# A change to a kernel

A Trainium2 kernel in raw Bass. Each change is traced through the code before it is run; then its result is given, and at the end why.

## The inputs

From the reference program:

~~~python
kernel_name = 'mk_macaron_d4_jaxref_r8_278f67'
~~~

The reference program's inputs, by name, type and shape:

~~~text
L0_attn_x: float32 [1, 2048, 128]
L0_attn_Wq: float32 [128, 1024]
L0_attn_Wk: float32 [128, 256]
L0_attn_Wv: float32 [128, 256]
L0_attn_Wconv: float32 [1536, 4]
L0_attn_Wa: float32 [128, 16]
L0_attn_Walpha: float32 [128, 16]
L0_attn_Wb: float32 [128, 4]
L0_attn_A_log: float32 [16]
L0_attn_dt_bias: float32 [16]
L0_attn_norm_w: float32 [64]
L0_attn_Wo: float32 [1024, 128]
L0_ffn_router_w: float32 [8, 128]
L0_ffn_router_b: float32 [8]
L0_ffn_expert_w: float32 [8, 128, 128]
L0_ffn_expert_b: float32 [8, 128]
L1_attn_W_in: float32 [128, 384]
L1_attn_b_in: float32 [384]
L1_attn_W_out: float32 [128, 128]
L1_attn_b_out: float32 [128]
L1_ffn_rw1: float32 [128, 128]
L1_ffn_rb1: float32 [128]
L1_ffn_rw2: float32 [128, 8]
L1_ffn_rb2: float32 [8]
L1_ffn_we1: float32 [8, 128, 512]
L1_ffn_be1: float32 [8, 512]
L1_ffn_we2: float32 [8, 512, 128]
L1_ffn_be2: float32 [8, 128]
L2_attn_guidance_trajectories: float32 [64, 128]
L2_ffn_router_gate: float32 [8, 128]
L2_ffn_w_gate: float32 [8, 512, 128]
L2_ffn_router_up: float32 [8, 128]
L2_ffn_w_up: float32 [8, 512, 128]
L2_ffn_router_down: float32 [8, 512]
L2_ffn_w_down: float32 [8, 128, 512]
L3_attn_a: float32 [128]
L3_attn_b: float32 [128]
L3_attn_w_out: float32 [128, 128]
L3_attn_b_out: float32 [128]
L3_ffn_router_w: float32 [128, 16]
L3_ffn_wg_r: float32 [16, 128, 32]
L3_ffn_wu_r: float32 [16, 128, 32]
L3_ffn_wd_r: float32 [16, 32, 128]
L3_ffn_wg_s: float32 [2, 128, 64]
L3_ffn_wu_s: float32 [2, 128, 64]
L3_ffn_wd_s: float32 [2, 64, 128]
~~~

## The kernel

This version passes the check below. Parts that the changes do not touch are left out, as marked.

~~~python
import numpy as np
import concourse.bass as bass
from concourse import mybir
from contextlib import ExitStack
F32 = mybir.dt.float32
BF16 = mybir.dt.bfloat16
ACT = mybir.ActivationFunctionType
ALU = mybir.AluOpType
AX = mybir.AxisListType
P = 128
D = 128
T = 2048
TB = 512
NB = T // TB
# ... lines 15 to 20 left out
SLOT_TILES = 2 * TPB + EXPERTS - 1
# ... lines 22 to 25 left out
        self.sem, self.start = sem, LEAD
    def at(self, n):
        return n + (self.start + 1)
class Later:
    def __init__(self, counter, by):
        self.counter, self.by, self.sem = counter, by, counter.sem
    def at(self, n):
        return self.counter.at(n + self.by)
class Kit:
# ... lines 35 to 46 left out
        self.bank = [psum[:, b * TB:(b + 1) * TB] for b in range(8)]
        self.two_banks = [psum[:, b * TB:(b + 2) * TB] for b in (0, 2, 4, 6)]
        self.row_pair = [psum[:, b * TB:(b + 2) * TB] for b in (0, 6)]
    def sbuf(self, name, shape, dtype=F32):
        return self.stack.enter_context(self.nc.sbuf_tensor(name, shape, dtype))
# ... lines 52 to 72 left out
class Norm:
    def __init__(self, k, st, xn, ring=None, variance_bank=1, early=False, later=0, centre_bank=0, ln="ln", copied_later=0, apart=False):
        self.k, self.xn, self.ring, self.early, self.apart = k, xn, ring, early, apart
# ... lines 76 to 83 left out
        self.normed = Later(k.counter(ln + "_normed"), later)
# ... lines 85 to 114 left out
    def act_deviation(self, act, n):
        act.wait_ge(self.variance.sem, self.variance.at(n))
        act.activation(self.sd[:, :], self.bank1[:, 0:P], ACT.Sqrt,
                       bias=self.k.ln_eps[:, :]).then_inc(self.deviation.sem, 1)
# ... lines 119 to 135 left out
class Route:
    def __init__(self, k, st, name, experts, routers, topk, denominator, rows, bias=None, later=0, bank=1, by_dma=False):
        self.k, self.E, self.R, self.topk, self.denominator, self.bias = k, experts, routers, topk, denominator, bias
        self.rows, self.bank1 = rows, k.bank[bank]
        W = self.W = experts * routers
# ... lines 141 to 149 left out
        self.sum = st(name + "_sum", [P, 2, G])
# ... lines 151 to 153 left out
        self.parts = None if by_dma else k.parts[name]
# ... lines 155 to 160 left out
        for i, (router, tokens) in enumerate(layers):
# ... lines 162 to 240 left out
    def dve_weigh_one(self, dve, expo, chosen):
        W, total, comb, rest = self.W, self.sum[:, 1, :], self.comb[:, :, :], self.rest[:, :, :]
        parts = [self.parts[:, :, part * W:(part + 1) * W] for part in range(3)]
# ... lines 244 to 280 left out
    def __init__(self, k, bias, later=0):
        self.k, self.d, self.bias, self.bank1, self.logT = k, k.desk, bias, k.bank[1], k.logT["route"]
# ... lines 283 to 343 left out
        for part, sign in ((0, -0.5), (1, 0.5)):
# ... lines 345 to 393 left out
class LinearDispatch:
    def __init__(self, k, later=0, bank=1):
# ... lines 396 to 458 left out
        for part, sign in ((0, -0.5), (1, 0.5)):
# ... lines 460 to 505 left out
    def row(self, n, r, i, j):
        at = (i * TPB + j) * ROUTERS + r
# ... lines 508 to 518 left out
class LinearDesk:
    def __init__(self, k, region):
        E, G, W = EXPERTS, TPB * ROUTERS, ROUTERS * EXPERTS
# ... lines 522 to 534 left out
        self.row = s("row", [P, NB, 2 * G], mybir.dt.uint32)
# ... lines 536 to 549 left out
        self.row = t("row", [P, NB, 2 * TPB], mybir.dt.uint32)
        self.tokens = t("tokens", [P, 2, TPB, D])
class Leftover:
    def __init__(self, k, gather, mix, turn, add, added, passed):
        self.k, self.gather, self.mix, self.turn, self.add, self.added, self.passed = k, gather, mix, turn, add, added, passed
    def wait(self, eng):
        eng.wait_ge(self.added.sem, self.added.at(NB - 1))
class WideWeights:
# ... lines 558 to 560 left out
        self.row_of = {("wide_route", n): self.first_row + n for n in range(NB)}
        self.here = k.counter("spread")
    def keep(self, sp, route, name, n):
        row = self.row_of[name, n]
# ... lines 565 to 571 left out
    def bring_block(self, sp, n):
        if n > 0:
            self.wait_block(sp, n - 1)
        row = self.row_of["wide_route", n]
        rows = self.k.row_store[row:row + 1, :, :].rearrange("i (c g) t -> i g c t", g=4)
# ... lines 577 to 579 left out
class Ahead:
    def __init__(self, k, st, stage, w, loaded, xn=None, banks=(1,), later=NB, norm_later=NB, centre_bank=0, bank=1, copied_later=0,
# ... lines 582 to 586 left out
        self.xn = k.xn if xn is None else xn
        self.token_bank = k.bank[token_bank]
        self.norm = Norm(k, st, self.xn, variance_bank=banks[0], later=norm_later, early=(stage in ("A1", "L1", "L2")),
                         centre_bank=centre_bank, copied_later=copied_later)
        self.second = Norm(k, st, self.xn, variance_bank=banks[1], later=norm_later, centre_bank=centre_bank if apart is None else apart,
                           early=(stage in ("L1", "L2")), copied_later=copied_later, apart=apart is not None) if len(banks) > 1 else None
# ... lines 593 to 690 left out
        for rows in k.slot_rows + k.linear_rows[0] + k.linear_rows[1]:
# ... lines 692 to 697 left out
        rows, a, b = self.where[name]
# ... lines 699 to 702 left out
        for part in range(3):
# ... lines 704 to 756 left out
        xn = k.xn
        rows = k.rows
        scaled = st("scaled", [P, 3, TB])
        norm = Norm(k, st, xn, variance_bank=5)
# ... lines 761 to 919 left out
def sorted_silu_ffn(k, w, loads=(), begun=None, follows=None, leave=False):
    nc, C = k.nc, 4
    TILES, RING, LAST, AHEAD = SLOT_TILES, 6, NB * SLOT_TILES - 1, 2
    HIDDEN = (0, 3, 4)
    with ExitStack() as s:
        st = lambda name, shape, dt=F32: s.enter_context(nc.sbuf_tensor(k.fresh(name), shape, dt))
        xn, d = k.xn, k.desk
# ... lines 927 to 933 left out
        norm = Norm(k, st, xn, early=True, centre_bank=5)
# ... lines 935 to 940 left out
        pre, hid = k.counter("hidden_pre"), k.counter("hidden_done")
# ... lines 942 to 948 left out
        early, linear = ahead and ahead.stage == "A1", ahead and ahead.stage == "L2"
# ... lines 950 to 1169 left out
        def _(act):
            def prepare(n, step):
# ... lines 1172 to 1175 left out
                elif step == "hidden":
                    act.wait_ge(r_pre.sem, r_pre.at(n))
                    act.activation(router_hidden[:, :], k.bank[1][:, :], ACT.Silu, bias=w["rb1"]).then_inc(r_hid.sem, 1)
# ... lines 1179 to 1190 left out
            def hidden_of(g):
                act.wait_ge(pre.sem, pre.at(g))
                act.wait_ge(y_ready.sem, y_ready.at(g - 3))
                for c in range(C):
                    act.activation(hidden[:, g % 3, c, :], k.bank[HIDDEN[g % 3]][:, c * P:(c + 1) * P], ACT.Silu,
                                   bias=ring[g % RING][:, C * P + c:C * P + c + 1]).then_inc(hid.sem, 1)
# ... lines 1197 to 1309 left out
def sorted_linear_ffn(k, w, loads=(), begun=None, follows=None, left=None):
    nc, C, HALVES, RING = k.nc, 4, 2 * TPB, 6
    TILES = ROUTERS * SLOT_TILES
# ... lines 1313 to 1315 left out
    with ExitStack() as s:
        st = lambda name, shape, dt=F32: s.enter_context(nc.sbuf_tensor(k.fresh(name), shape, dt))
        xn, d = k.xn, k.linear_desk
# ... lines 1319 to 1322 left out
        norm = Norm(k, st, xn, early=True, apart=True)
# ... lines 1324 to 1327 left out
        made, evicted = k.counter("lin_made"), k.counter("lin_evicted")
# ... lines 1329 to 1398 left out
        def _(pool):
            def at_tile(n, m):
                pool.wait_ge(made.sem, made.at(n * TILES + m))
# ... lines 1402 to 1408 left out
            def gather(n, when):
                step = 0
                for j, r in ((j, r) for j in range(TPB) for r in range(ROUTERS)):
# ... lines 1412 to 1417 left out
                    for i in range(2):
                        when(step)
                        step += 1
                        pool.indirect_dma_start(back[:, j % 2, 2 * r + i, :], None, k.linear_y[r][n % 2][:, :],
                                                route.row(n, r, i, j)).then_inc(gathered[j % 2].sem, 16)
# ... lines 1423 to 1436 left out
        def _(pe):
# ... lines 1438 to 1452 left out
            def expand(n, m):
# ... lines 1454 to 1465 left out
                pe.matmul(k.bank[bank_of(n, m)][:, :], turned[:, q % 2, t % 4, :],
                          w["up" if r else "gate"][:, bass.ds(experts[r][t] * TB, TB)], start=True, stop=True).then_inc(made.sem, 1)
# ... lines 1468 to 1499 left out
            def route_block(n, step):
                if n == NB:
                    return
                if step == 0:
                    pe.wait_ge(norm.normed.sem, norm.normed.at(n))
# ... lines 1505 to 1540 left out
            def down(n, q):
# ... lines 1542 to 1552 left out
                else:
                    into = [m for m in range(TILES) if bank_of(n + 1, m) == bank]
                    if into:
                        pe.wait_ge(evicted.sem, evicted.at((n + 1) * TILES + into[-1]))
# ... lines 1557 to 1560 left out
            def down_logits(n):
                if n == NB - 2 and ahead:
                    pe.wait_ge(ahead.second.normed.sem, ahead.second.normed.at(1))
# ... lines 1564 to 1611 left out
        def _(act):
# ... lines 1613 to 1617 left out
            def evict(n, m):
                i = n * TILES + m
                act.wait_ge(made.sem, made.at(i))
# ... lines 1621 to 1806 left out
def shared_routed_ffn(k, w, loads=(), begun=None, follows=None):
    nc, C = k.nc, 4
    C1 = C + 1
    with ExitStack() as s:
        st = lambda name, shape, dt=F32: s.enter_context(nc.sbuf_tensor(k.fresh(name), shape, dt))
        local = Carve(k.wide_tiles)
        xn = k.xn
# ... lines 1814 to 1816 left out
        norm = Norm(k, st, xn, variance_bank=7)
# ... lines 1818 to 1834 left out
        def normed(i, step):
# ... lines 1836 to 1847 left out
        def _(pe):
            def logits(n):
                pe.wait_ge(norm.normed.sem, norm.normed.at(n))
# ... lines 1851 to 1982 left out
        norm = Norm(k, st, driven, variance_bank=5)
# ... lines 1984 to 2059 left out
def window_attention(k, w, follows=None):
    nc, G, NT = k.nc, 64, T // P
    V = P + G
    with ExitStack() as s:
        st = Carve(k.big_upper)
        xn = st("xn", [P, NT, V])
        parts = st("parts", [P, NT, V + 1])
# ... lines 2067 to 2089 left out
        def two_banks(b, at=0):
# ... lines 2091 to 2093 left out
        def of(t, b):
# ... lines 2095 to 2185 left out
        def _(act):
# ... lines 2187 to 2189 left out
            def deviate(b):
# ... lines 2191 to 2195 left out
                act.activation(of(rstd, b), of(var, b), ACT.Sqrt, scale=1.0 / D, bias=k.ln_eps[:, :]).then_inc(deviation.sem, 1)
            def magnitude(b):
# ... lines 2198 to 2202 left out
                act.activation(of(mag, b), of(mag_sq, b), ACT.Sqrt).then_inc(mag_ready.sem, 1)
# ... lines 2204 to 2225 left out
            act.activation(parts[:, :, V:V + 1].rearrange("p t o -> p (t o)"), mag[:, :], ACT.Tanh, scale=2.0).then_inc(weight_ready.sem, 1)
# ... lines 2227 to 2245 left out
        def _(dve):
# ... lines 2247 to 2267 left out
            def keep_parts(b):
                dve.wait_ge(diffed.sem, diffed.at(b))
                dve.tensor_copy(parts[:, b * TPB:(b + 1) * TPB, 0:V], two_banks(b, 2)[:, :, 0:V]).then_inc(parts_ready.sem, 1)
            def values(b):
                for t in range(TPB):
                    i = tile(b, t)
                    dve.tensor_scalar(parts[:, i, 0:P], parts[:, i, 0:P], weight[:, i:i + 1], None, ALU.mult)
                dve.wait_ge(exped.sem, exped.at(b))
                dve.reciprocal(of(total, b), of(total, b))
                dve.drain()
                dve.scalar_tensor_tensor(of(blend, b), of(total, b), 0.4, parts[:, b * TPB:(b + 1) * TPB, V], ALU.mult, ALU.mult)
                dve.drain()
                for t in range(TPB):
                    i = tile(b, t)
                    last = dve.tensor_scalar(parts[:, i, P:V], parts[:, i, P:V], blend[:, i:i + 1], None, ALU.mult)
                last.then_inc(values_ready.sem, 1)
            def invert_sums(b):
# ... lines 2285 to 2287 left out
                dve.reciprocal(of(wsum, b), of(wsum, b)).then_inc(sum_ready.sem, 1)
# ... lines 2289 to 2336 left out
def softmax_attention(k, w, scratch, follows=None):
    nc = k.nc
    HEADS, HD, GH = 16, 8, 4
    GROUPS, KT, QB = HEADS // GH, T // P, NB
    STEPS = GROUPS * QB
    SCALE = HD ** -0.5
# ... lines 2343 to 2348 stand in the diff
    q_parts, k_parts, row_parts, inverse_rows = scratch
    with ExitStack() as s:
        st = lambda name, shape, dt=F32: s.enter_context(nc.sbuf_tensor(k.fresh(name), shape, dt))
        xn = k.xn[:, :]
        q_ops = k.big_low[:, 0:8192].bitcast(BF16).rearrange("p (b q h t) -> p b q h t", b=2, q=QB, h=GH)
        group_cols = KT * GH * 32
        as_group = lambda t: t.rearrange("p (t h m) -> p t h m", h=GH, m=32)
        v_group = [as_group(xn), as_group(k.big_low[:, 8192:8192 + group_cols])]
        k_ops = st("k_ops", [P, 2, GH, T], BF16)
        row_k = [k.big_tail[:, b * (T // 2):(b + 1) * (T // 2)].bitcast(BF16) for b in range(2)]
        row_q = [k.first[:, b * (T // 2):(b + 1) * (T // 2)].bitcast(BF16) for b in range(2)]
        v_all = [t[:, :].bitcast(F32).rearrange("p (t c) -> p t c", c=P) for t in (k.rows, k.down_rows)]
        row_of = ((row_k[0], 0), (row_q[0], 1))
# ... lines 2362 to 2368 stand in the diff
        highest = low("highest", [P, 2, GH * TPB, 4])
        neg_max = low("neg_max", [P, GH * TPB])
        max_rest = low("max_rest", [P, GH * TPB])
        max_parts = low("max_parts", [P, P], BF16)
        max_rows = low("max_rows", [3 * GH * TPB, P], BF16)
# ... lines 2374 to 2381 stand in the diff
                 "ones_made", "inverse_kept",
                 "neg_made", "row_pre", "row_out", "row_made", "queries_loaded", "sums_packed")
        (pre, out, split, v_pre, v_out, v_ready, max_loaded, row_scores, row_max, max_split,
         max_turned, max_out, scores, expd, summed, sums_out, sums_dealt, inverted, inverse_back, normalised, y_ready,
         x_done, ones_made, inverse_kept, neg_made, row_pre, row_out, row_made, queries_loaded, packed) = (k.counter(x) for x in names)
        kept, loaded, rows_loaded = ([k.counter(f"{x}_{b}") for b in range(2)] for x in ("qk_kept", "operands_loaded", "rows_loaded"))
        def dma(counter, n):
            return n * 16 + counter.start
# ... lines 2390 to 2397 stand in the diff
        RING_OF = TILES_OF + 1
        TURN_SLOT = GH * (TURN_AT + 1)
        def ring_at(i, m):
            return i * RING_OF + m + (1 if m >= TURN_SLOT and i + 1 < STEPS else 0)
        def ring_bank(at):
            return k.bank[2 + at % 3]
        def wait_ring(eng, at):
# ... lines 2405 to 2410 left out
            else:
                eng.wait_ge(expd.sem, expd.at(i * TILES_OF + slot - (1 if slot > TURN_SLOT and i + 1 < STEPS else 0)))
        ahead = follows(k, Carve(k.big_low[:, 0:8 * TB]), later=0, banks=(1, 6), apart=6, token_bank=0, copied_later=NB) if follows else None
        def load_row_queries(eng, g):
            for h in range(GH):
                for qp in range(2):
                    for kp in range(2):
                        at = 32 * h + 16 * qp + 8 * kp
                        eng.dma_start(row_q[g % 2][at:at + 8, :], row_parts[qp, :, g * GH + h, :]).then_inc(rows_loaded[g % 2].sem, 16)
        with nc.Block() as block:
            @block.sync
            def _(sp):
                def store_parts(n, j):
                    sp.wait_ge(split.sem, split.at(2 * n + j))
                    for part in range(3):
                        src = parts[:, n % 2, j, part, :]
                        if j == 0:
                            sp.dma_start(q_parts[part, :, n, :, :].rearrange("d h t -> h d t"), src).then_inc(kept[n % 2].sem, 16)
# ... lines 2429 to 2431 left out
                        else:
                            sp.dma_start(k_parts[part, :, :, n * TB:(n + 1) * TB].rearrange("d h t -> h d t"),
                                         src).then_inc(kept[n % 2].sem, 16)
                def load_row_keys(g):
                    if g > 1:
                        sp.wait_ge(row_scores.sem, row_scores.at(PAIRS_OF * (g - 1) * QB - 1))
                    for h in range(GH):
                        for qp in range(2):
                            at = 32 * h + 16 * qp
# ... lines 2441 to 2446 stand in the diff
                    for qp in parts:
                        r = qp * 3 * HD
# ... lines 2449 to 2451 left out
                        sp.dma_start(k_ops[r:r + 3 * HD, g % 2, :, :].rearrange("d h t -> d (h t)"),
                                     k_parts[:, :, heads, :].rearrange("k d h t -> (k d) (h t)")).then_inc(loaded[g % 2].sem, 16)
                def load_first_keys(n):
                    sp.wait_ge(kept[n % 2].sem, dma(kept[n % 2], (n // 2 + 1) * STORES))
                    if n == 0:
                        sp.wait_ge(ones_made.sem, ones_made.at(0))
# ... lines 2458 to 2473 left out
                def deal_sums(i):
# ... lines 2475 to 2477 left out
                    sp.dma_start(inverse[:, :], sums[HD:P:32, i % 2, :]).then_inc(sums_dealt.sem, 16)
# ... lines 2479 to 2487 left out
                def pack_sums(i):
                    g, qb = divmod(i, QB)
                    sp.wait_ge(normalised.sem, normalised.at(i))
                    for h in range(GH):
                        at = HD * (g * GH + h)
                        sp.dma_start(attn[at:at + HD, qb * TB:(qb + 1) * TB], sums[32 * h:32 * h + HD, i % 2, :]).then_inc(packed.sem, 16)
# ... lines 2494 to 2516 left out
            def _(pool):
                def split_operand(n, j):
                    pool.wait_ge(out.sem, out.at(2 * n + j))
                    part = lambda p: parts[:, n % 2, j, p, :]
# ... lines 2521 to 2526 left out
                def split_max(i):
                    n = GH * TPB
                    pool.wait_ge(neg_made.sem, neg_made.at(i))
# ... lines 2530 to 2539 left out
                def values(g):
                    if g > 1:
                        pool.wait_ge(summed.sem, summed.at((g - 1) * QB * KT - 1))
                    bias = w["v_bias"][:, g * 32:(g + 1) * 32].rearrange("p (h d) -> p h d", d=HD)
                    for half in range(2):
                        at = slice(half * KT // 2, (half + 1) * KT // 2)
                        last = pool.tensor_tensor(v_group[g % 2][:, at, :, 0:HD],
                                                  v_all[half][:, :, g * 32:(g + 1) * 32].rearrange("p t (h d) -> p t h d", d=HD),
                                                  bias.unsqueeze(1).to_broadcast([P, KT // 2, GH, HD]), ALU.add)
                    last.then_inc(v_ready.sem, 1)
# ... lines 2550 to 2558 stand in the diff
                for n in range(NB):
                    for j in range(2):
# ... lines 2561 to 2565 left out
                for g in range(2):
                    pool.memset(v_group[g][:, :, :, HD:HD + 1], 1.0)
                pool.drain()
# ... lines 2569 to 2574 stand in the diff
                        values(i // QB + 1)
                    if i > 0:
                        normalise(i - 1)
                    if i + 1 < STEPS:
                        split_max(i + 1)
                if ahead:
# ... lines 2581 to 2604 stand in the diff
                                           start=True, stop=True)
                        mm.then_inc(v_pre.sem, 1)
                def row_pair(m):
                    i, hp, qt, kb = pair_at(m)
                    g = i // QB
# ... lines 2610 to 2616 stand in the diff
                        pe.wait_ge(rows_loaded[g % 2].sem, dma(rows_loaded[g % 2], ROW_OPERANDS * ((g + 1) // 2)))
                    if m > 1:
                        pe.wait_ge(row_max.sem, row_max.at(m - 2))
                    for h in (2 * hp, 2 * hp + 1):
                        rows = slice(32 * h, 32 * h + 32)
                        at = i % QB * TB + qt * P
                        mm = pe.matmul(k.row_pair[hp][:, (h % 2) * TB:(h % 2 + 1) * TB], row_q[g % 2][rows, at:at + P],
                                       row_k[g % 2][rows, kb * TB:(kb + 1) * TB], start=True, stop=True)
                    mm.then_inc(row_scores.sem, 1)
                def turn_max(i):
                    pe.wait_ge(max_split.sem, max_split.at(i))
                    if i == 0:
                        pe.wait_ge(row_max.sem, row_max.at(PAIRS_OF - 1))
                        into = k.bank[6]
                    else:
                        at = (i - 1) * RING_OF + TURN_SLOT
                        wait_ring(pe, at)
                        into = ring_bank(at)
                    pe.transpose(into[:, 0:P // 2].bitcast(BF16), max_parts[:, :],
                                 k.ident_bf[:, :]).then_inc(max_turned.sem, 1)
                def score(i, m):
                    g, kt, h = i // QB, m // GH, m % GH
# ... lines 2639 to 2649 left out
                def sum_values(i, kt):
                    g = i // QB
                    pe.wait_ge(expd.sem, expd.at(i * TILES_OF + (kt * GH + GH - 1)))
# ... lines 2653 to 2659 left out
                def turn_last():
                    pe.wait_ge(sums_out.sem, sums_out.at(STEPS - 1))
# ... lines 2662 to 2664 left out
                    pe.wait_ge(inverted.sem, inverted.at(STEPS - 1))
# ... lines 2666 to 2674 left out
                def project_last():
                    others = (GROUPS - 1) * GH * HD
                    pe.wait_ge(packed.sem, dma(packed, GH * (STEPS - 1)))
                    pe.wait_ge(x_done.sem, x_done.at(QB - 2))
                    pe.matmul(k.bank[7][:, :], w["out"][0:others, 0:D], attn[0:others, (QB - 1) * TB:T], start=True, stop=False)
                    turn_last()
# ... lines 2681 to 2701 stand in the diff
                for i in range(STEPS):
# ... lines 2703 to 2709 stand in the diff
                                pe.wait_ge(x_done.sem, x_done.at(i - 1 - FIRST_PROJECTED))
                                row_pair(pair - 1)
                            if i > 0 or kt > 0:
                                sum_values(i if kt > 0 else i - 1, (kt - 1) % KT)
                        if h < GH - 1:
                            continue
                        if i == STEPS - 1 and ahead:
                            if kt == 0:
                                pe.wait_ge(row_max.sem, row_max.at(PAIRS_OF * STEPS - 1))
# ... lines 2719 to 2725 left out
                            elif kt == 4:
                                ahead.second.pe_spread(pe, 1)
                            elif kt == 5:
                                ahead.pe(pe, "tokens")
                        if kt == TURN_AT and i + 1 < STEPS:
                            turn_max(i + 1)
                        if more:
                            row_pair(pair)
# ... lines 2734 to 2755 stand in the diff
                        if n > 1:
                            act.wait_ge(kept[n % 2].sem, dma(kept[n % 2], STORES * (n // 2)))
                        act.activation(parts[:, n % 2, j, 0, :], made[:, :], ACT.Identity,
                                       bias=w["qk_bias"][:, j:j + 1]).then_inc(out.sem, 1)
                    else:
                        act.wait_ge(v_pre.sem, v_pre.at(n))
                        act.activation(v_all[n // 2][:, n % 2 * TPB:(n % 2 + 1) * TPB, :].rearrange("p t c -> p (t c)"), made[:, :],
                                       ACT.Copy).then_inc(v_out.sem, 1)
# ... lines 2764 to 2770 left out
                def exponential(i, m):
                    kt, h = m // GH, m % GH
                    act.wait_ge(scores.sem, scores.at(i * TILES_OF + m))
                    if h == 0 and (i > 0 or kt > 1):
                        act.wait_ge(summed.sem, summed.at(i * KT + kt - 2))
                    act.activation(probs[:, kt % 2, h, :], ring_bank(ring_at(i, m))[:, :], ACT.Exp, scale=SCALE).then_inc(expd.sem, 1)
                def copy_sums(i):
                    act.wait_ge(summed.sem, summed.at(i * KT + (KT - 1)))
                    if i > 0:
# ... lines 2780 to 2789 stand in the diff
                        exponential(i, m)
                        if m == 2 and i > 0:
                            copy_sums(i - 1)
                        if m == TURN_AT * GH + 3 and i + 1 < STEPS:
                            max_rows_out(i + 1)
                        if i == STEPS - 1 and ahead and m % GH == GH - 1:
# ... lines 2796 to 2798 left out
                            elif m // GH == 2:
                                ahead.second.act_deviation(act, 1)
                            elif m // GH == 5:
                                ahead.act(act, "tokens")
                copy_sums(STEPS - 1)
                act.wait_ge(max_turned.sem, max_turned.at(STEPS + 1))
# ... lines 2805 to 2815 stand in the diff
                    into = highest[:, i % 2, :, kb:kb + 1].rearrange("p (h q) o -> p h (q o)", q=TPB)[:, 2 * hp:2 * hp + 2, qt:qt + 1]
                    dve.tensor_reduce(into, k.row_pair[hp].rearrange("p (h t) -> p h t", h=2), AX.X, ALU.max).then_inc(row_max.sem, 1)
                    if m % PAIRS_OF == PAIRS_OF - 1:
                        dve.drain()
                        dve.wait_ge(max_split.sem, max_split.at(i - 1))
                        dve.tensor_reduce(neg_max[:, :], highest[:, i % 2, :, :], AX.X, ALU.max,
                                          negate=True).then_inc(neg_made.sem, 1)
# ... lines 2823 to 2825 left out
                def divide_last():
                    dve.wait_ge(max_turned.sem, max_turned.at(STEPS))
# ... lines 2828 to 2834 left out
                    xb = k.x[:, qb * TB:(qb + 1) * TB]
                    dve.scalar_tensor_tensor(xb, k.bank[7][:, :], w["out_bias"], xb, ALU.add, ALU.add).then_inc(x_done.sem, 1)
                row_operand(0, 0)
# ... lines 2838 to 2853 stand in the diff
                            row_highest(pair)
                        if i == STEPS - 1 and ahead:
                            ahead.dve(dve, {3: "invert", 4: "norm", 8: "choose", 10: "weigh", 11: "place"}.get(kt))
                            if kt == 3:
                                ahead.second.dve_invert(dve, 1)
                            elif kt == 4:
# ... lines 2860 to 2867 stand in the diff
                    ("queries_loaded", 9), ("operands_loaded_0", FIRST_OPERANDS + OPERANDS), ("operands_loaded_1", GROUPS // 2 * OPERANDS),
                    ("rows_loaded_0", ROW_OPERANDS), ("rows_loaded_1", GROUPS // 2 * ROW_OPERANDS), ("max_loaded", STEPS), ("sums_dealt", STEPS - 1), ("inverse_kept", STEPS - 1), ("inverse_back", GH * (STEPS - 1)),
                    ("sums_packed", GH * (STEPS - 1))):
        k.counters[name].start += 16 * n
    norm.passed()
    k.passed({"qk_pre": 2 * NB, "qk_out": 2 * NB, "qk_split": 2 * NB, "v_pre": NB, "v_out": NB, "v_ready": GROUPS,
# ... lines 2874 to 2880 stand in the diff
    gates = GateTables(k, w, by_head)
    tiles = ChunkTiles(k, scratch, by_head)
    project_and_convolve(k, w, scratch, gates, tiles)
    run_chunks(k, w, gates, tiles, follows)
class GateTables:
# ... lines 2886 to 2899 left out
    def of(self, i):
# ... lines 2901 to 2915 left out
    def act_logs(self, act, i):
# ... lines 2917 to 2925 left out
        act.activation(tmp, tmp, ACT.Ln, bias=self.w["one"]).then_inc(self.act_step.sem, 1)
# ... lines 2927 to 2958 left out
    def sp_keep(self, sp, i):
        sp.wait_ge(self.dve_step.sem, self.dve_step.at(3 * i + 2))
        for rows, t in zip(self.by_head, (self.since, self.steps)):
            sp.dma_start(rows[self.of(i), :, :].rearrange("c h t -> (c h) t"), t[:, i, :]).then_inc(self.rows_kept.sem, 16)
# ... lines 2963 to 2967 left out
class ChunkTiles:
    def __init__(self, k, scratch, by_head):
        G, R, HD, PAIRS = 4, 4, 64, 2
# ... lines 2971 to 3015 left out
def project_and_convolve(k, w, scratch, gates, tiles):
    nc = k.nc
    TILES, KTILE = 12, 8
    st = Carve(k.big_high[:, 0:TAPS_AT])
    ring = [st(f"xn{b}", [P, 3 + TB]) for b in range(2)]
    norm = Norm(k, st, None, ring=[xn[:, 3:] for xn in ring])
    pre = st("pre", [P, 2, 3 + TB])
# ... lines 3023 to 3030 left out
    made, copied, haloed, convolved, taps_ready = (
# ... lines 3032 to 3035 left out
    def item(n, j):
        return n * 8 + (j // 3 * 2 + j % 3)
# ... lines 3038 to 3040 left out
    with nc.Block() as block:
        @block.tensor
        def _(pe):
# ... lines 3044 to 3051 left out
            def block_of(n, nxt, prev):
                xn = ring[n % 2]
                pe.wait_ge(norm.normed.sem, norm.normed.at(n))
                for j in range(TILES):
                    if j % 3 < 2:
                        pe.wait_ge(copied.sem, copied.at(item(n, j) - 2))
                        pe.matmul(banks[j % 3][:, :], w["proj"][:, j, :], xn[:, 3:],
                                  start=True, stop=True).then_inc(made.sem, 1)
                    else:
# ... lines 3061 to 3067 left out
                        mm.then_inc(made.sem, 1)
# ... lines 3069 to 3086 left out
        def _(act):
            def copy(n, j):
# ... lines 3089 to 3091 left out
                act.wait_ge(made.sem, made.at(n * TILES + j))
                act.wait_ge(convolved.sem, convolved.at(item(n, j) - 2))
# ... lines 3094 to 3097 left out
            def finish(n, j):
                if j % 3 < 2:
                    act.wait_ge(convolved.sem, convolved.at(item(n, j)))
                    src = acc[:, j % 3, :]
                else:
                    act.wait_ge(made.sem, made.at(n * TILES + j))
# ... lines 3104 to 3128 left out
        def _(pool):
# ... lines 3130 to 3133 left out
            def block_of(n, nxt, prev):
                for j in range(TILES):
# ... lines 3136 to 3138 left out
                    pool.wait_ge(copied.sem, copied.at(item(n, j)))
                    pool.tensor_tensor(pre[:, s, 0:3], halo[:, j, 0:3], nought[:, 0:3], ALU.add)
                    pool.drain()
                    pool.tensor_tensor(halo[:, j, 0:3], pre[:, s, TB:TB + 3], nought[:, 0:3], ALU.add).then_inc(haloed.sem, 1)
# ... lines 3143 to 3155 left out
        def _(dve):
            def sums(n):
# ... lines 3158 to 3160 left out
            def block_of(n, nxt, prev):
                if not nxt:
                    gates.dve_begin(dve, 0)
                for j in range(TILES):
                    s = j % 3
                    if s < 2:
                        dve.wait_ge(haloed.sem, haloed.at(item(n, j)))
# ... lines 3168 to 3210 left out
def run_chunks(k, w, tables, tiles, follows):
    nc = k.nc
    G, R, HD, PAIRS = 4, 4, 64, 2
# ... lines 3214 to 3237 left out
    with ExitStack() as s:
# ... lines 3239 to 3263 left out
        def _(pe):
# ... lines 3265 to 3345 left out
            def chunk(c, b, nxt, prev):
# ... lines 3347 to 3360 left out
                if not nxt:
                    ahead.pe(pe, "spread")
                    pe.wait_ge(ahead.norm.normed.sem, ahead.norm.normed.at(0))
# ... lines 3364 to 3398 left out
        def _(act):
# ... lines 3400 to 3405 left out
            def o_copies(c, last=False):
                act.wait_ge(o_turned.sem, o_turned.at(c * 2 - 1))
                act.wait_ge(u_made.sem, u_made.at(c * 6 + 5))
                for half in (1, 0):
                    into = lambda t: t[:, :, :, half, :].rearrange("q p r f -> q (p r) f")
                    made = o_bank[half][:, :].rearrange("q (a f) -> q a f", f=HD)
                    if last:
                        act.activation(into(o_sq), made, ACT.Square)
                    act.activation(into(o), made, ACT.Copy).then_inc(o_out.sem, 1)
            def squares(c):
# ... lines 3416 to 3425 left out
                act.activation(o_var[:, :, :, :], o_sum[:, :, :, :], ACT.Sqrt, scale=1.0 / HD,
                               bias=var_eps[:, :]).then_inc(sd_ready.sem, 1)
# ... lines 3428 to 3674 left out
def pieces(**a):
# ... lines 3676 to 3682 left out
        for part in range(3):
# ... lines 3684 to 3689 left out
    out = {
# ... lines 3691 to 3693 left out
            "before": np.triu(np.full((P, P), 1 / P, f), 1), "tile_no": np.tile(np.arange(16, dtype=f)[None], (P, 1)),
# ... lines 3695 to 3745 left out
        "A1": {
# ... lines 3747 to 3751 left out
            "row_less": np.stack([np.tile(np.repeat(np.array(rest, f), 8), 4) for rest in ((0, -1, 0, -1), (0, 0, -1, -1))], 1),
# ... lines 3753 to 3774 left out
    where, at = {}, 0
# ... lines 3776 to 3780 left out
        rows, a, b = where[name]
# ... lines 3782 to 3796 left out
def build(nc, dram, where, x_in, x_out, stages=STAGES):
    with ExitStack() as stack:
# ... lines 3799 to 3804 left out
        resident.update(A0=first[:, 0:width["A0"]], L3=first[:, 0:width["L3"]],
                        A3=first[:, width["L3"]:width["L3"] + width["A3"]],
                        A1=second[:, 0:width["A1"]], A2=second[:, 0:width["A2"]])
# ... lines 3808 to 3814 left out
        k.big_low = big[:, 0:12500]
# ... lines 3816 to 3822 left out
        k.big_mid = big[:, 16768:21504]
        k.probs = k.sbuf("probs", [P, 8 * TB])
        k.x = k.sbuf("x", [P, T])
        k.xn = k.sbuf("xn", [P, T])
        k.centre, k.mean, k.ident, k.ln_eps, k.before, k.tile_no = (
            piece("const", n) for n in ("centre", "mean", "ident", "ln_eps", "before", "tile_no"))
# ... lines 3829 to 3840 left out
        k.rows = k.sbuf("rows", [P, T], BF16)
# ... lines 3842 to 3851 left out
        k.parts = {n: k.sbuf(n + "_parts", [P, TPB, P], BF16) for n in ("route",)}
# ... lines 3853 to 3863 left out
        with nc.Block() as block:
            @block.sync
            def _(sp):
# ... lines 3867 to 3869 left out
                sp.dma_start(k.x[:, TB:T], x_in[:, TB:T]).then_inc(x_here, 16)
# ... lines 3871 to 3916 left out
        def next_one(name):
            def made(kit, st, **more):
# ... lines 3919 to 3962 left out
~~~

## The check

Each version is built for the chip and then run in the instruction-level simulator with its race detector on. The run must end, and the outputs must be finite and agree with the reference within bounds. A version can fail by a data race, a semaphore race, a deadlock, NaN or inf, wrong values, a read of memory that it has not written, or a refusal by the build. The simulator fills memory that was never written with NaN and refuses most reads of bytes that still belong to an earlier tile. The race detector takes semaphore waits and drains, with what follows from them, as order. Queue order serves between TensorE's matmuls and transposes, except in the row-tile case below; on another engine it does not order a compute instruction's write after an earlier compute instruction's read, whatever the distance. It also counts as data races, when nothing orders them, two engines on one PSUM bank and 32-partition quadrant, reads included; two matmuls from different row tiles of one tiling mode into one bank and quadrant; and two Pool instructions in which different Q7 cores both read or both write the same 16 partitions, the cores being counted from each operand's start partition. A wait on an engine's compute instruction covers its earlier compute instructions. Most reads of SBUF or PSUM bytes last written under another tensor's name are refused, padding included.

## Change 1, to the kernel above

~~~diff
--- before.py
+++ after.py
@@ -2343,6 +2343,13 @@
     TILES_OF = KT * GH
     PAIRS_OF = 2 * GH * TPB
     AHEAD = PAIRS_OF + 8
+    BEGUN, MORE_AT = PAIRS_OF + 3, (1, 4, 7, 10, 12)
+    ITEM_AT = {0: ("row", 1, 0), 1: ("v", 0, 0), 2: ("qk", 1, 0), 5: ("row", 2, 0), 6: ("qk", 1, 1), 8: ("v", 1, 0), 9: ("qk", 2, 0),
+               11: ("row", 3, 0), 12: ("qk", 2, 1), 14: ("v", 2, 0), 15: ("qk", 3, 0), 17: ("row", 1, 1), 18: ("qk", 3, 1),
+               20: ("row", 2, 1), 22: ("row", 3, 1), 23: ("v", 3, 0)}
+    ITEMS = [("row", 0, 0), ("row", 0, 1), ("qk", 0, 0), ("qk", 0, 1), *ITEM_AT.values()]
+    ROW_ITEMS = [(n, j) for kind, n, j in ITEMS if kind == "row"]
+    KEYS_AT = {2: 1, 9: 2, 16: 3}
     M_ROW = 72
     OPERANDS, ROW_OPERANDS, STORES = 12, 24, 8
     FIRST_OPERANDS = 3 * NB + 9
@@ -2362,7 +2369,7 @@
         early = Carve(k.probs[:, :])
         norm = Norm(k, early, xn, early=True)
         parts = early("qk_parts", [P, 2, 2, 3, TB], BF16)
-        row_high = [early("row_high_k", [P, TB], BF16)]
+        row_high = [early("row_high_0", [P, TB], BF16)]
         whole = k.big_low[:, 8192:8192 + 4 * TB].rearrange("p (a t) -> p a t", a=4)
         probs = k.probs[:, :].rearrange("p (b h t) -> p b h t", b=2, h=GH)
         low = Carve(k.big_low[:, 8192 + group_cols:12500])
@@ -2374,8 +2381,9 @@
         sums = low("sums", [P, 2, TB])
         inverse = low("inverse", [P, GH * TB // P])
         by_sum = low("by_sum", [P, TB])
-        row_high.append(low("row_high_q", [P, TB], BF16))
-        row_whole = [sums[:, 0, :], sums[:, 1, :]]
+        row_high.append(low("row_high_1", [P, TB], BF16))
+        row_high.append(k.big_mid[:, T + TB:T + TB + TB // 2].bitcast(BF16))
+        row_whole = [sums[:, 0, :], sums[:, 1, :], k.big_mid[:, T:T + TB]]
         names = ("qk_pre", "qk_out", "qk_split", "v_pre", "v_out", "v_ready",
                  "max_loaded", "row_scores", "row_max", "max_split", "max_turned", "max_out", "scores", "exponentials",
                  "summed", "sums_out", "sums_dealt", "sums_inverted", "inverse_back", "normalised", "y_ready", "x_done",
@@ -2390,8 +2398,14 @@
         def pair_at(m):
             i, hp = m // PAIRS_OF, m % 2
             return (i, hp, m // 2 % 4, m // 8) if i == 0 else (i, hp, m % PAIRS_OF // 8, m // 2 % 4)
+        def pairs_before(i, kt):
+            if i == 0:
+                return BEGUN + 2 * kt + sum(1 for at in MORE_AT if at < kt)
+            return min(AHEAD + PAIRS_OF * i + 2 * kt, PAIRS_OF * STEPS)
         def last_pair_before(i, kt):
-            return min(AHEAD + PAIRS_OF * i + 2 * kt, PAIRS_OF * STEPS) - 1
+            return pairs_before(i, kt) - 1
+        def item_bank(kind, n, j):
+            return k.bank[2 + ITEMS.index((kind, n, j)) % 4]
         TURN_AT, PROJECT_AT, LAST = 13, 10, (STEPS - 1) % 2
         FIRST_PROJECTED = STEPS - QB
         attn = k.big_mid[:, 0:T]
@@ -2441,6 +2455,8 @@
                             sp.dma_start(row_k[g % 2][at:at + 16, :], k_parts[0:2, :, g * GH + h, :].rearrange("k d t -> (k d) t")
                                          ).then_inc(rows_loaded[g % 2].sem, 16)
                 def load_operands(g, parts):
+                    if g == 1 and 0 in parts:
+                        sp.wait_ge(ones_made.sem, ones_made.at(1))
                     if g > 1:
                         sp.wait_ge(scores.sem, scores.at(TILES_OF * (g - 1) * QB - 1))
                     heads = slice(g * GH, (g + 1) * GH)
@@ -2550,9 +2566,11 @@
                 def normalise(i):
                     pool.wait_ge(inverse_back.sem, dma(inverse_back, GH * (i + 1)))
                     pool.tensor_tensor(sums[:, i % 2, :], sums[:, i % 2, :], by_sum[:, :], ALU.mult).then_inc(normalised.sem, 1)
-                pool.memset(k_ops[64:P, :, :, :].bitcast(F32), BF16_ONES)
-                pool.memset(k.big_low[64:P, 0:8192], 0.0)
-                pool.drain()
+                def fill_operands(b):
+                    pool.memset(k_ops[64:P, b, :, :].bitcast(F32), BF16_ONES)
+                    pool.memset(k.big_low[64:P, b * 4096:(b + 1) * 4096], 0.0)
+                    pool.drain()
+                fill_operands(0)
                 pool.memset(max_parts[:, :], 0.0)
                 pool.memset(by_sum[:, :], 1.0)
                 pool.drain().then_inc(ones_made.sem, 1)
@@ -2569,6 +2587,8 @@
                 pool.wait_ge(v_out.sem, v_out.at(NB - 1))
                 values(0)
                 split_max(0)
+                fill_operands(1)
+                pool.drain().then_inc(ones_made.sem, 1)
                 values(1)
                 for i in range(STEPS):
                     if i % QB == 0 and i > 0 and i // QB + 1 < GROUPS:
@@ -2581,24 +2601,23 @@
                     ahead.pool(pool)
             @block.tensor
             def _(pe):
-                def item(n, which):
-                    at = 5 * n + which
+                def item(kind, n, j):
+                    at = ITEMS.index((kind, n, j))
                     if at > 3:
-                        drained = (at - 4) // 5, (at - 4) % 5
-                        if drained[1] < 2:
-                            pe.wait_ge(row_out.sem, row_out.at(2 * drained[0] + drained[1]))
-                        elif drained[1] < 4:
-                            pe.wait_ge(out.sem, out.at(2 * drained[0] + drained[1] - 2))
+                        was, of, part = ITEMS[at - 4]
+                        if was == "row":
+                            pe.wait_ge(row_out.sem, row_out.at(ROW_ITEMS.index((of, part))))
+                        elif was == "qk":
+                            pe.wait_ge(out.sem, out.at(2 * of + part))
                         else:
-                            pe.wait_ge(v_out.sem, v_out.at(drained[0]))
-                    if which == 0:
-                        pe.wait_ge(norm.normed.sem, norm.normed.at(n))
-                    into = k.bank[2 + at % 4]
+                            pe.wait_ge(v_out.sem, v_out.at(of))
+                    pe.wait_ge(norm.normed.sem, norm.normed.at(n))
+                    into = item_bank(kind, n, j)
                     tokens = xn[:, n * TB:(n + 1) * TB]
-                    if which < 2:
-                        pe.matmul(into[:, :], w["row_k" if which == 0 else "row_q"], tokens, start=True, stop=True).then_inc(row_pre.sem, 1)
-                    elif which < 4:
-                        pe.matmul(into[:, :], w["qk"][:, which - 2, :], tokens, start=True, stop=True).then_inc(pre.sem, 1)
+                    if kind == "row":
+                        pe.matmul(into[:, :], w["row_q" if j else "row_k"], tokens, start=True, stop=True).then_inc(row_pre.sem, 1)
+                    elif kind == "qk":
+                        pe.matmul(into[:, :], w["qk"][:, j, :], tokens, start=True, stop=True).then_inc(pre.sem, 1)
                     else:
                         for t in range(TPB):
                             mm = pe.matmul(into[:, t * P:(t + 1) * P], xn[:, n * TB + t * P:n * TB + (t + 1) * P], w["v"],
@@ -2610,7 +2629,7 @@
                     if m == 0:
                         pe.wait_ge(norm.normed.sem, norm.normed.at(NB - 1))
                     if m < PAIRS_OF and m % 8 == 0:
-                        pe.wait_ge(row_made.sem, row_made.at(max(2 * kb, 1)))
+                        pe.wait_ge(row_made.sem, row_made.at(max(ROW_ITEMS.index((kb, 0)), 1)))
                     elif m == PAIRS_OF:
                         pe.wait_ge(row_made.sem, row_made.at(2 * NB - 1))
                     elif m % (PAIRS_OF * QB) == 0:
@@ -2681,21 +2700,18 @@
                     pe.wait_ge(sums_out.sem, sums_out.at(STEPS))
                     pe.matmul(k.bank[7][:, :], w["out"][:, D:2 * D], sums[:, LAST, :], start=False, stop=True).then_inc(y_ready.sem, 1)
                 norm.pe_centre(pe, NB - 1)
-                item(0, 0)
-                item(0, 1)
+                item("row", 0, 0)
+                item("row", 0, 1)
                 norm.pe_variance(pe, NB - 1)
-                item(0, 2)
-                item(0, 3)
+                item("qk", 0, 0)
+                item("qk", 0, 1)
                 norm.pe_spread(pe, NB - 1)
-                for at in range(4, 7):
-                    item(at // 5, at % 5)
                 for m in range(PAIRS_OF):
                     row_pair(m)
-                    at = 7 + m // 2
-                    if m % 2 == 1 and at < 5 * NB:
-                        item(at // 5, at % 5)
+                    if m in ITEM_AT:
+                        item(*ITEM_AT[m])
                 turn_max(0)
-                for m in range(PAIRS_OF, AHEAD):
+                for m in range(PAIRS_OF, BEGUN):
                     if m == PAIRS_OF + 1:
                         pe.wait_ge(max_out.sem, max_out.at(0))
                     row_pair(m)
@@ -2703,7 +2719,7 @@
                     for m in range(TILES_OF):
                         kt, h = m // GH, m % GH
                         score(i, m)
-                        pair = AHEAD + PAIRS_OF * i + 2 * kt
+                        pair, pair_end = pairs_before(i, kt), pairs_before(i, kt + 1)
                         more = pair < PAIRS_OF * STEPS
                         if h == 2:
                             if kt == PROJECT_AT + 1 and more and i > FIRST_PROJECTED:
@@ -2734,22 +2750,22 @@
                         if kt == PROJECT_AT and i > FIRST_PROJECTED:
                             project(i - 1, last_pair_before(i, kt))
                         elif more:
-                            row_pair(pair + 1)
+                            for later in range(pair + 1, pair_end):
+                                row_pair(later)
                 sum_values(STEPS - 1, KT - 1)
                 project_last()
             @block.scalar
             def _(act):
-                def item(n, which):
-                    made = k.bank[2 + (5 * n + which) % 4]
-                    if which < 2:
-                        at = 2 * n + which
+                def item(kind, n, j):
+                    made = item_bank(kind, n, j)
+                    if kind == "row":
+                        at = ROW_ITEMS.index((n, j))
                         act.wait_ge(row_pre.sem, row_pre.at(at))
-                        act.wait_ge(row_made.sem, row_made.at(at - 2))
-                        bias = w["row_bias"][:, which:which + 1]
-                        act.activation(row_whole[which], made[:, :], ACT.Identity, bias=bias)
-                        act.activation(row_high[which][:, :], made[:, :], ACT.Identity, bias=bias).then_inc(row_out.sem, 1)
-                    elif which < 4:
-                        j = which - 2
+                        act.wait_ge(row_made.sem, row_made.at(at - 3))
+                        bias = w["row_bias"][:, j:j + 1]
+                        act.activation(row_whole[at % 3], made[:, :], ACT.Identity, bias=bias)
+                        act.activation(row_high[at % 3][:, :], made[:, :], ACT.Identity, bias=bias).then_inc(row_out.sem, 1)
+                    elif kind == "qk":
                         act.wait_ge(pre.sem, pre.at(2 * n + j))
                         act.wait_ge(split.sem, split.at(2 * n + j - 2))
                         act.activation(whole[:, j, :], made[:, :], ACT.Identity, bias=w["qk_bias"][:, j:j + 1])
@@ -2780,10 +2796,11 @@
                         act.wait_ge(packed.sem, dma(packed, GH * i))
                     act.activation(sums[:, i % 2, :], k.bank[5][:, :], ACT.Copy).then_inc(sums_out.sem, 1)
                 norm.act_square(act, NB - 1)
-                for at in range(5 * NB):
-                    if at == 2:
-                        norm.act_deviation(act, NB - 1)
-                    item(at // 5, at % 5)
+                item("row", 0, 0)
+                item("row", 0, 1)
+                norm.act_deviation(act, NB - 1)
+                for of in ITEMS[2:]:
+                    item(*of)
                 max_rows_out(0)
                 for i in range(STEPS):
                     for m in range(TILES_OF):
@@ -2805,11 +2822,12 @@
                 act.activation(sums[:, LAST, :], k.bank[3][:, :], ACT.Copy).then_inc(sums_out.sem, 1)
             @block.vector
             def _(dve):
-                def row_operand(n, which):
-                    rows, less = row_of[which]
-                    dve.wait_ge(row_out.sem, row_out.at(2 * n + which))
-                    dve.scalar_tensor_tensor(rows[:, n * TB:(n + 1) * TB], row_high[which][:, :], w["row_less"][:, less:less + 1],
-                                             row_whole[which], ALU.mult, ALU.add).then_inc(row_made.sem, 1)
+                def row_operand(n, j):
+                    rows, less = row_of[j]
+                    at = ROW_ITEMS.index((n, j))
+                    dve.wait_ge(row_out.sem, row_out.at(at))
+                    dve.scalar_tensor_tensor(rows[:, n * TB:(n + 1) * TB], row_high[at % 3][:, :], w["row_less"][:, less:less + 1],
+                                             row_whole[at % 3], ALU.mult, ALU.add).then_inc(row_made.sem, 1)
                 def row_highest(m):
                     i, hp, qt, kb = pair_at(m)
                     dve.wait_ge(row_scores.sem, row_scores.at(m))
@@ -2838,16 +2856,16 @@
                 row_operand(0, 1)
                 norm.dve_invert(dve, NB - 1)
                 norm.dve_norm(dve, NB - 1)
-                row_operand(1, 0)
-                row_operand(1, 1)
-                for m in range(AHEAD):
+                for m in range(BEGUN):
                     row_highest(m)
-                    at = 7 + m // 2
-                    if m % 2 == 1 and at < 5 * NB and at % 5 < 2:
-                        row_operand(at // 5, at % 5)
+                    if m in KEYS_AT:
+                        row_operand(KEYS_AT[m], 0)
+                    if m == PAIRS_OF - 1:
+                        for n in range(1, NB):
+                            row_operand(n, 1)
                 for i in range(STEPS):
                     for kt in range(KT):
-                        pair = AHEAD + PAIRS_OF * i + 2 * kt
+                        pair, pair_end = pairs_before(i, kt), pairs_before(i, kt + 1)
                         if kt == 4 and i > 0:
                             invert(i - 1)
                         if pair < PAIRS_OF * STEPS:
@@ -2860,8 +2878,8 @@
                                 ahead.second.dve_norm(dve, 1)
                         if kt == PROJECT_AT and i > FIRST_PROJECTED:
                             add_to_x(i - 1 - FIRST_PROJECTED)
-                        if pair < PAIRS_OF * STEPS:
-                            row_highest(pair + 1)
+                        for later in range(pair + 1, pair_end):
+                            row_highest(later)
                 divide_last()
                 add_to_x(QB - 1)
     for name, n in (*((f"qk_kept_{b}", NB // 2 * STORES) for b in range(2)),
@@ -2874,7 +2892,7 @@
               "row_scores": STEPS * PAIRS_OF, "row_max": STEPS * PAIRS_OF, "max_split": STEPS, "max_turned": STEPS + 2,
               "max_out": STEPS, "scores": STEPS * TILES_OF, "exponentials": STEPS * TILES_OF, "summed": STEPS * KT,
               "sums_out": STEPS + 1, "sums_inverted": STEPS, "normalised": STEPS - 1, "y_ready": QB, "x_done": QB,
-              "ones_made": 1, "neg_made": STEPS, "row_pre": 2 * NB, "row_out": 2 * NB, "row_made": 2 * NB})
+              "ones_made": 2, "neg_made": STEPS, "row_pre": 2 * NB, "row_out": 2 * NB, "row_made": 2 * NB})
 CH = 128
 NCH = T // CH
 def gated_kernel_attention(k, w, scratch, by_head, follows):
~~~

### Trace

1. Hunks in order.
- Constants: BEGUN = PAIRS_OF+3 = 35, MORE_AT, ITEM_AT, ITEMS, ROW_ITEMS and KEYS_AT.
- Row buffers: three `row_high`/`row_whole`. The third pair lies in `k.big_mid` columns 2560:2816 and 2048:2560.
- `pairs_before` and `item_bank`.
- SP: `load_operands(1, ...)` waits `ones_made.at(1)`.
- Pool: the memsets are split into `fill_operands(b)`. The second call comes after `split_max(0)`.
- PE/ACT `item` is keyed by kind. Banks are 2..5 and the semaphores are row_pre, row_out, pre, out, v_pre, v_out.
- `row_pair` waits by ROW_ITEMS. PE issue order and the pair counts per kt change.
- DVE: `row_operand` order, BEGUN and the tail loops.
- `ones_made` is passed as 2.

2. ITEMS by index: 0 row00, 1 row01, 2 qk00, 3 qk01, 4 row10, 5 v0, 6 qk10, 7 row20, 8 qk11, 9 v1, 10 qk20, 11 row30, 12 qk21, 13 v2, 14 qk30, 15 row11, 16 qk31, 17 row21, 18 row31, 19 v3. That is 8 row, 8 qk and 4 v, with qk still in (n, j) order, so `pre.at(2 * n + j)` stays true. ROW_ITEMS is 00, 01, 10, 20, 30, 11, 21, 31.

3. Banks: index 4 takes bank 2 and waits row_out.at(0). Index 12 takes bank 2 and waits out.at(3), since item 8 is qk11. Index 19 takes bank 5 and waits item 15, row_out.at(5). Each wait names the bank's former reader. The row pairs use banks 0,1 and 6,7, so they do not meet the items.

4. Do the three row buffers rotate safely? ACT at row item 3 waits row_made.at(0), item 5 waits at(2), and item 7 waits at(4), then writes buffer at%3. DVE makes them in the same order: 0, 1, then 10 after m=2, 20 after m=9, 30 after m=16, and 11, 21, 31 after m=31. Reuse is ordered by `act.wait_ge(row_made.sem, row_made.at(at - 3))`.

5. Is there a cycle? PE at m=8 waits row_made.at(2), which DVE gives after row_highest(2) and row_out.at(2), and item 4 was issued at m=0. PE at m=16 waits at(3), given after m=9, with item 7 issued at m=5. PE at m=24 waits at(4), given after m=16, with item 11 issued at m=11. At m=32 it waits row_made.at(7). DVE's last three need row_out 5..7, issued at m=17, 20 and 22. ACT for row31 needs row_made.at(4). `turn_max(0)` needs Pool's split_max(0), which needs neg_made.at(0) (after m=31) and v_out.at(3) (issued at m=23). No cycle appears.

6. Pair accounting: pairs_before(0,0)=35, (0,1)=37, and (0,2)=40, because kt=1 takes three pairs. (0,13)=35+26+5=66 and (0,16)=35+32+5=72, which equals pairs_before(1,0)=40+32. PE and DVE use the same ranges. turn_max(1) at kt=13 needs pair 63, already issued. The last step is capped at 512.

7. Reuse of the third buffer's bytes: attn is `k.big_mid[:, 0:T]`, columns 0:2048, so the scratch at 2048:2816 is clear of it and below 4736. Whether another view covers these columns stands in left-out lines. ACT writes both views before DVE reads them.

8. Scratch against later writers: copy_sums(0) writes sums[:,0], and exponential writes k.probs, where row_high_0 lies. Both follow a score, and PE waited row_made.at(7) at pair 32 before that. Closed by `elif m == PAIRS_OF`.

9. Do the ring banks 2..4 still hold undrained items at the first scores? PE passes turn_max(0), which waits max_split(0). Pool gave that after v_out.at(3), and v3 is ACT's last item. All items have been drained by then.

10. Pool's values(0) overwrites xn. v_out.at(3) follows v3, the last PE item, so every reader of xn has finished. The memsets of v_group before that wait rest on left-out lines 2561-2565. A guard there naming v3 would still cover the moved row items, since v3 remains last.

11. Operands of group 1: loads put rows 0..71 in k_ops half 1, and the memset covers rows 64..127, so they overlap at 64..71. SP waits `ones_made.at(1)`, which sits on a drain after both memsets. It does so only when part 0 is in the list; the call order is left out, and part 0 going first would serve. The fill needs split_max(0), which needs the stores but not these loads, so no cycle is printed. q_ops half 1 is columns 4096:8192, which matches the `b * 4096` slice. PE sees the fill through SP and the loads.

12. Pool neighbours of the new fill. Old order: memset k_ops[64:P], memset big_low[64:P], `pool.drain()`, then memset max_parts[:, :]. max_parts and by_sum lie above column 10240 and share no bytes with the filled columns. A second drain carrying ones_made follows anyway, so the middle drain had only the change of start partition to separate. The check counts as a race two Pool instructions in which different Q7 cores both write the same 16 partitions, with cores counted from the operand's start.

13. New order: `split_max(0)`, then `pool.memset(k_ops[64:P, 1, :, :]...)`. split_max writes max_parts from partition 0, so partitions 64-79 fall to core 4. The memset starts at partition 64, so 64-79 fall to core 0. fill_operands drains only after its memsets, and nothing printed stands between. The Trainium skill's GPSIMD Engine Reference states that consecutive Pool instructions are not a barrier between Q7 cores. Does split_max end in a drain? Lines 2530-2539 are left out. Neighbouring helpers attach the increment to the last arithmetic instruction (`last.then_inc(v_ready.sem, 1)`, `ALU.mult).then_inc(normalised.sem, 1)`), with no drain. An inner drain would cover values(0) but not split_max's final write.

14. After the fill, values(1) starts at partition 0 and stands behind two drains, so it is ordered. The first fill opens the Pool stream of the block and has no printed neighbour ahead of it.

15. Weighing: schedule, banks, buffers and counters all close. The open place is the memset from partition 64 right behind split_max's full-partition write, where no printed line drains. If that write is undrained, the detector reports a Pool race. A drain hidden at the end of split_max would turn this into a pass. The forecast is a data race, with moderate confidence.

Verdict before the run: it fails with a data race (chance of passing: 45 in 100).

### Result

The version passed the check.

## Why change 1 passed

A near version failed with a data race:

~~~text
RaceCondition: Single-core race (core 0)
WRITE(xn) without proper synchronization with prior op READ(xn) which is PE instruction #2886, but this WRITE is only synchronized with PE instructions through #2881.
Prior Instruction I-9966 :  PE Matmult wait:S[ln_normed]>=22 out=[dt.float32@psum_set+1536:[[4096, 128], [1, 512]]] in=[dt.float32@xn_set+512:[[2048, 128], [1, 512]], dt.float32@w_gates_or_A1_or_A2_set+386:[[1031, 128], [1, 128]]] start_tensor_calc=True stop_tensor_calc=True tile_size=(128, 128) tile_position=(0, 0)  update:S[row_pre_or_lin_down_made]++1
[cut]
~~~

From that version to this one:

~~~diff
--- before.py
+++ after.py
@@ -2346,6 +2346,6 @@
     BEGUN, MORE_AT = PAIRS_OF + 3, (1, 4, 7, 10, 12)
     ITEM_AT = {0: ("row", 1, 0), 1: ("v", 0, 0), 2: ("qk", 1, 0), 5: ("row", 2, 0), 6: ("qk", 1, 1), 8: ("v", 1, 0), 9: ("qk", 2, 0),
-               11: ("row", 3, 0), 12: ("qk", 2, 1), 14: ("v", 2, 0), 15: ("qk", 3, 0), 17: ("v", 3, 0), 18: ("qk", 3, 1),
-               20: ("row", 1, 1), 22: ("row", 2, 1), 24: ("row", 3, 1)}
+               11: ("row", 3, 0), 12: ("qk", 2, 1), 14: ("v", 2, 0), 15: ("qk", 3, 0), 17: ("row", 1, 1), 18: ("qk", 3, 1),
+               20: ("row", 2, 1), 22: ("row", 3, 1), 23: ("v", 3, 0)}
     ITEMS = [("row", 0, 0), ("row", 0, 1), ("qk", 0, 0), ("qk", 0, 1), *ITEM_AT.values()]
     ROW_ITEMS = [(n, j) for kind, n, j in ITEMS if kind == "row"]
~~~

The easiest place to break is `xn`, because `v_group[0]` is `as_group(xn)` and Pool's `values(0)` writes it after `pool.wait_ge(v_out.sem, v_out.at(NB - 1))`. The `v_group` memset also writes it, ahead of that wait and behind lines that are left out. The rule, from the check's wording, is that a wait on an engine's compute instruction covers its earlier compute instructions, and what follows from its own earlier waits, but not later ones. That wait therefore protects `xn` only if no item is issued on TensorE after v3. This version's `ITEM_AT` ends with `23: ("v", 3, 0)`, index 19, the last item.

The near version issued v3 at m=17 and rows 11, 21 and 31 at m=20, 22 and 24. Its message names a matmul reading `xn_set+512` (block 1) into `psum_set+1536` (bank 3) and incrementing `row_pre`. That is row 11, index 17 there: 2 + 17 % 4 = 3.

The cover ended at #2881, which is likely qk31, issued at m=18. Two two-matmul row pairs, m=19 and m=20, then lead to #2886. Which Pool write raced, `values(0)` or a `v_group` memset, the message does not say. Row 11 also feeds a row operand that no printed Pool line waits for before `values(0)`.

The rotation of three row buffers is held by `act.wait_ge(row_made.sem, row_made.at(at - 3))`. Behaviour on a chip: not run.

The trace in hindsight. Step 13 went wrong. It took `split_max(0)` followed by `pool.memset(k_ops[64:P, b, :, :].bitcast(F32), BF16_ONES)` as a likely Pool race, assuming that `split_max` ends without a drain because `values` and `normalise` put their increments on arithmetic. The hazard is a real one, but the absence of a drain was never shown. The printed code also has the other pattern, `pool.drain().then_inc(ones_made.sem, 1)`, and it drains between the partition-64 memsets and the `max_parts` memset, so imitation of two helpers proved nothing. The pass shows that the detector found the pair ordered or harmless; likely a drain, which no printed line confirms.

Step 10 had the decisive place and closed it properly by v3 being the last item, yet step 15 ranked the guess above it. The recounted numbers in steps 2 to 6 hold. The race of step 13 was not reported in the passing version.

To carry over. When matmuls that share an input buffer are reordered, check that the one whose completion frees the buffer for another engine's write is still the last reader issued. Do not forecast a Pool core race from a drain's presumed absence in a helper.
